# A change to a kernel

A Trainium2 kernel in raw Bass. Each change is traced through the code before it is run; then its result is given, and at the end why.

## The inputs

The reference program's inputs, by name, type and shape:

~~~text
x: float32 [32, 64, 128]
ctx_1024: float32 [32, 64, 128]
L0_xattn_Wq: float32 [128, 128]
L0_xattn_bq: float32 [128]
L0_xattn_Wk: float32 [128, 128]
L0_xattn_bk: float32 [128]
L0_xattn_Wv: float32 [128, 128]
L0_xattn_bv: float32 [128]
L0_xattn_Wo: float32 [128, 128]
L0_xattn_bo: float32 [128]
L0_ffn_w_gate: float32 [128, 8]
L0_ffn_w_g: float32 [8, 128, 176]
L0_ffn_w_u: float32 [8, 128, 176]
L0_ffn_w_d: float32 [8, 176, 128]
L1_xattn_Wq: float32 [128, 128]
L1_xattn_bq: float32 [128]
L1_xattn_Wk: float32 [128, 128]
L1_xattn_bk: float32 [128]
L1_xattn_Wv: float32 [128, 128]
L1_xattn_bv: float32 [128]
L1_xattn_Wo: float32 [128, 128]
L1_xattn_bo: float32 [128]
L1_ffn_gate_w: float32 [128, 8]
L1_ffn_W1: float32 [8, 128, 512]
L1_ffn_b1: float32 [8, 512]
L1_ffn_W2: float32 [8, 512, 128]
L1_ffn_b2: float32 [8, 128]
~~~

## The kernel

This version passes the check below. Parts that the changes do not touch are left out, as marked.

~~~python
import itertools
from contextlib import ExitStack
import numpy as np
import concourse.bass as bass
from concourse import mybir
F32 = mybir.dt.float32
F16 = mybir.dt.float16
BF16 = mybir.dt.bfloat16
U32 = mybir.dt.uint32
ALU = mybir.AluOpType
ACT = mybir.ActivationFunctionType
AX = mybir.AxisListType
P = 128
SEQ = 64
PER_TILE = P // SEQ
D = 128
HEADS = 16
HD = D // HEADS
PAIRS = HEADS // 2
QUADS = 4
QUAD = HEADS // QUADS
HALF = HEADS * SEQ // 2
VW = HD + 1
EXPERTS = 8
# ... lines 25 to 30 left out
K0 = 2 * STEPS0
LAG0 = 3
G = 4
EPS = 1e-5
WSCALE = 1024.0
ASCALE = 16.0
ROW = D + 4
SLOTS = 2048
ST = 256
MT = 23
LOADS = 4
FILLS = 16
SORT_PARTS = ((0, 4), (4, 8), (8, 10), (10, 12), (12, 14), (14, 15), (15, 16))
TABLE = 192
HI_ROW, LO_ROW, HI2_ROW = 0, 32, 64
# ... lines 46 to 48 left out
def build(nc, a, out):
    tokens = a["x"].shape[0] * a["x"].shape[1]
    TILES = tokens // P
    GROUPS = TILES // G
    GT = G * P
    with ExitStack() as ctx:
# ... lines 55 to 59 left out
        mv = sb("mean_var", [P, TILES, 2], F32)
        rstd = sb("rstd", [P, TILES], F32)
        mv_now = sb("mv_now", [P, 2 * G, 2], F32)
        act_warm = sb("act_warm", [P, 2], F32)
        zero_eps = sb("zero_eps", [P, 2], F32)
        b1_now = sb("b1_now", [P, STEPS1, MT], F32)
        minus_half = sb("minus_half", [P, 1], F32)
        stats = sb("stats", [P, 2 * G, 6], F32)
        wait_carrier = sb("wait_carrier", [P, 2], F32)
        ident = sb("ident", [P, P], F32)
        ident16 = sb("ident16", [P, P], F16)
        iota8 = sb("iota8", [P, EXPERTS], F32)
# ... lines 72 to 88 left out
        gate_w = sb("gate_w", [P, 2, 2, EXPERTS], F16)
        b2_rows = sb("b2_rows", [P, EXPERTS, D], F16)
# ... lines 91 to 119 left out
        b2_raw = q_T[0:33, :, :].rearrange("p i n -> p (i n)").bitcast(F32)[:, 0:EXPERTS * D].rearrange("p (e d) -> p e d", e=EXPERTS)
        b2_hi = q_T[0:33, 1, 0:EXPERTS * D].rearrange("p (e d) -> p e d", e=EXPERTS)
# ... lines 122 to 141 left out
        p_f = carve([2, 4 * P], F32)
# ... lines 143 to 149 left out
        xT32 = carve([2, GT], F32)
# ... lines 151 to 154 left out
        act_f = carve([4, GT], F32)
        gated = carve([4, GT], F32)
        hid = carve([4, 2, GT], F16)
        combT = carve([tokens], F16)
# ... lines 159 to 165 stand in the diff
        top_f = carve([TILES, 2], F32)
        diff = carve([TILES], F32)
        prob = carve([TILES, 2], F32)
        one_hot = carve([2, TILES, EXPERTS], F32)
        comb = carve([TILES, EXPERTS], F32)
        comb_words = used[0]
        comb16 = carve([TILES, P], F16)
# ... lines 173 to 178 left out
        place = carve([TILES, 2], F32).bitcast(U32)
# ... lines 180 to 189 left out
        xT_now = fx[:, 0, 0:2 * P].rearrange("p (n k) -> p n k", n=2)
        xs_T = fx[:, 1, :].bitcast(F16).rearrange("p (m i k) -> p m i k", m=2, i=2)
        hid1 = area[:, 2048:6144].bitcast(F16).rearrange("p (n i k) -> p n i k", n=8, i=2)
        ys = area[:, 6144:7168].rearrange("p (n h d) -> p n h d", n=4, h=2)
# ... lines 194 to 208 stand in the diff
        SUM = [F[1][f"sum{n}"] for n in range(GROUPS)]
# ... lines 210 to 213 left out
        w_out = [wg, wu, wd]
        chunks = [a["L1_ffn_W1"][e:e + 2].rearrange("e d f -> d e f") for e in range(0, EXPERTS, 2)]
        chunks += [a["L1_ffn_W2"][e:e + 2].rearrange("e (j p) d -> p (e j) d", p=P) for e in range(0, EXPERTS, 2)]
        CHUNK_STEPS = (2, 7, 12, 17)
        VALUES_AT = ((0,), (1,), (2, 3), (4, 5))
        PIECE_STEPS = (1, 3, 5, 7, 9, 11)
        PIECES = len(PIECE_STEPS)
        x_dram = a["x"].rearrange("b s d -> (b s) d").rearrange("(t p) d -> p t d", p=P)
# ... lines 222 to 321 left out
        def _(act):
# ... lines 323 to 354 left out
            def attention(l):
                q = A
                def step(t):
# ... lines 358 to 380 left out
                    if alive(t + 2):
                        for h in range(2):
                            act.wait_ge(q["fold"], 2 * T + 5 + h)
                            positive_wait(act, q["p_ps"], 2 * T + 1 + h)
                            nc.scalar.activation(probs[:, t % 2, h * HALF:(h + 1) * HALF], ps[:, 2 * (t % 2) + h, :], ACT.Exp,
                                                 scale=float(HD) ** -0.5 / ASCALE ** 2).then_inc(q["ex"], 1)
                    if alive(t + 1):
                        positive_wait(act, q["p_lop"], T)
                        nc.scalar.activation(p_f[:, (t + 1) % 2, :], ps[:, 5, :], ACT.Copy).then_inc(q["p_f"], 1)
                    if l == 1 and alive(t - 2):
                        rows_normalise(t - 2)
# ... lines 392 to 401 stand in the diff
                act.wait_ge(F[1]["nm"], j + 1)
                nc.scalar.activation(rows32[:, j, 0:D], x[:, j, :], ACT.Identity, bias=shift[:, j:j + 1], scale=rstd[:, j:j + 1]).then_inc(F[1]["xh"], 1)
            def turned_rows(j):
                q = F[1]
# ... lines 406 to 415 stand in the diff
                    if alive(t - 2):
                        rows_normalise(t - 2)
                    if alive(t - 3):
                        turned_rows(t - 3)
# ... lines 420 to 434 stand in the diff
                    if n < N0:
                        act.wait_ge(q["up"], n + 1)
                        positive_wait(act, q["gt"], n - 3)
                        nc.scalar.activation(act_f[:, n % 4, :], ps[:, n % 2, :], ACT.Silu, scale=1 / WSCALE).then_inc(q["act"], 1)
                    if n >= 1:
# ... lines 440 to 445 stand in the diff
                        nc.scalar.activation(w12[:, 0, c, :], w_stage[:, c % 2, :], ACT.Copy, scale=WSCALE).then_inc(s["ch_hi"], 1)
            def experts1():
                q = F[1]
                def slots_high(j):
                    act.wait_ge(q["slots_ps"], j + 1)
                    positive_wait(act, q["up"], 2 * j - 2)
                    nc.scalar.activation(xs_T[:, j % 2, 0, :], ps[:, 4 + j % 2, 0:ST], ACT.Copy).then_inc(q["xs_hi"], 1)
                def weigh(j):
                    act.wait_ge(q["down"], j + 1)
                    positive_wait(act, SO[j % 4], 32 * (j // 4))
                    nc.scalar.activation(ys[:, j % 4, :, :], ps[:, 6 + j % 2, 0:ST].rearrange("p (h d) -> p h d", h=2), ACT.Copy,
                                         scale=1 / WSCALE).then_inc(q["y"], 1)
# ... lines 458 to 497 left out
            for g in range(GROUPS):
# ... lines 499 to 503 left out
                    context_high(g + 2)
# ... lines 505 to 511 stand in the diff
            act.wait_ge(F[0]["res"], GROUPS)
            turned_queries(1, 0)
            for g in range(GROUPS):
                values_high(1, VALUES_AT[g][0])
                if g == 0:
                    act.wait_ge(F[0]["res"], GROUPS + 1)
# ... lines 518 to 526 left out
        def _(pool):
# ... lines 528 to 549 left out
            def attention(l):
                q = A
                def step(t):
                    T = TILES * l + t
                    if l == 1 and alive(t - 2):
                        j = t - 2
                        pool.wait_ge(s["ag"], j + 3 * TILES + 1)
                        nc.gpsimd.tensor_tensor(rstd[:, j:j + 1], mv[:, j, 1:2], minus_half[:, 0:1], ALU.pow).then_inc(s["rs"], 1)
# ... lines 558 to 567 stand in the diff
                        positive_wait(pool, q["mt_ps"], T + 2)
# ... lines 569 to 572 left out
                        nc.gpsimd.tensor_tensor(m_lo, m4, m_hi, ALU.subtract).then_inc(q["ml"], 1)
# ... lines 574 to 584 left out
            def scatter(t):
# ... lines 586 to 588 left out
                pool.wait_ge(q["place"], next(p for p, (t0, t1) in enumerate(SORT_PARTS) if t0 <= t < t1) + 1)
                pool.wait_ge(q["xh"], t + 1)
# ... lines 591 to 605 stand in the diff
                rstds(G * g, G, G * g, g % 2 * G)
# ... lines 607 to 613 stand in the diff
                nc.gpsimd.tensor_tensor(hid[:, n % 4, 1, :], gated[:, n % 4, :], hid[:, n % 4, 0, :],
                                        ALU.subtract).then_inc(q["lo"], 1)
                g, k = divmod(n - 6, STEPS0)
                if g >= 1 and k == 0:
                    rstds(G * (g - 1), G, G * (g - 1) + 2 * TILES)
                if g >= 1 and 1 <= k <= G:
# ... lines 620 to 636 left out
        def _(dve):
# ... lines 638 to 709 left out
            def attention(l):
# ... lines 711 to 729 left out
                def step(t):
# ... lines 731 to 739 left out
                    if alive(t - 1):
                        dve.wait_ge(q["o_ps"], T)
                        o = ps[:, 6, 0:PAIRS * PER_TILE * 2 * VW].rearrange("p (a b h v) -> p a b h v", b=2, h=2, v=VW)
                        nc.vector.reciprocal(rden[:, u, :].rearrange("p (a h) -> p a h", h=2), o[:, :, 0, :, HD]).then_inc(q["rd"], 1)
                        dve.wait_ge(q["rd"], T)
                        positive_wait(dve, q["ot_ps"], T - 2)
                        for b in range(PER_TILE):
                            rows = slice(64 * b, 64 * b + 64)
                            nc.vector.tensor_tensor(
# ... lines 749 to 780 stand in the diff
                        positive_wait(dve, q["ml"], T + 2)
# ... lines 782 to 784 left out
                    if alive(t - 1):
                        dve.wait_ge(q["y_ps"], T)
                        nc.vector.scalar_tensor_tensor(x[:, t - 1, :], ps[:, 7, P:2 * P], inv, x[:, t - 1, :], ALU.mult, ALU.add).then_inc(q["res"], 1)
# ... lines 788 to 814 left out
                nc.vector.tensor_copy(logits[:, r, :], ps[:, 7, c:c + n * EXPERTS].rearrange("p (t e) -> p t e", e=EXPERTS)).then_inc(q["lg"], 1)
# ... lines 816 to 822 left out
                nc.vector.tensor_copy(rows32[:, r, D:D + 2], top_i[:, r, 0:2]).then_inc(q["rk"], 1)
# ... lines 824 to 827 left out
                nc.vector.tensor_tensor(chosen16[:, r, :], pick[:, r, 0, :], pick[:, r, 1, :], ALU.add).then_inc(q["a16"], 1)
# ... lines 829 to 836 left out
                nc.vector.tensor_tensor(bases[:, (i + 1) % 2, :], ps[:, 7, 384:392], base, ALU.add).then_inc(q["bs"], 1)
# ... lines 838 to 842 left out
                    nc.vector.tensor_reduce(place[:, r, :], picked[:, 0:n, :, :], axis=AX.X, op=ALU.add).then_inc(q["place"], 1)
# ... lines 844 to 851 left out
                nc.vector.tensor_tensor(diff, top_v[:, :, 1], top_v[:, :, 0], ALU.subtract).then_inc(q["pr"], 1)
                dve.wait_ge(q["ex"], 1)
                nc.vector.tensor_scalar(diff, prob[:, :, 1], 1.0, None, ALU.add).then_inc(q["pr"], 1)
# ... lines 855 to 857 left out
                nc.vector.tensor_tensor(prob[:, :, 1], prob[:, :, 1], prob[:, :, 0], ALU.mult).then_inc(q["pr"], 1)
            def tile_table(q):
                over_e = lambda ap: ap.unsqueeze(1).broadcast_to([P, MT, EXPERTS])
                over_t = lambda ap: ap.unsqueeze(2).broadcast_to([P, MT, EXPERTS])
                nc.vector.tensor_tensor(counts, bases[:, len(SORT_PARTS) % 2, :], first_row, ALU.subtract).then_inc(q["rk"], 1)
# ... lines 863 to 866 left out
                nc.vector.tensor_reduce(tiles_of, spans, axis=AX.X, op=ALU.add).then_inc(q["rk"], 1)
                dve.wait_ge(q["rk"], next(rank_steps))
                nc.vector.tensor_tensor(spans, upto, tiles_of.unsqueeze(1).broadcast_to([P, EXPERTS, EXPERTS]), ALU.mult).then_inc(q["rk"], 1)
                dve.wait_ge(q["rk"], next(rank_steps))
                nc.vector.tensor_reduce(ends, spans, axis=AX.X, op=ALU.add).then_inc(q["rk"], 1)
                dve.wait_ge(q["rk"], next(rank_steps))
                nc.vector.tensor_tensor(passed, over_t(tile_id), over_e(ends), ALU.is_ge).then_inc(q["rk"], 1)
                dve.wait_ge(q["rk"], next(rank_steps))
                nc.vector.tensor_reduce(tile_e, passed, axis=AX.X, op=ALU.add).then_inc(q["rk"], 1)
                dve.wait_ge(q["rk"], next(rank_steps))
                nc.vector.tensor_scalar(expert_i, tile_e, EXPERTS - 1.0, None, ALU.min).then_inc(q["tbl"], 1)
                nc.vector.tensor_tensor(weighed, passed, over_e(tiles_of), ALU.mult).then_inc(q["rk"], 1)
                dve.wait_ge(q["rk"], next(rank_steps))
                nc.vector.tensor_reduce(tile_n, weighed, axis=AX.X, op=ALU.add).then_inc(q["rk"], 1)
                dve.wait_ge(q["rk"], next(rank_steps))
                nc.vector.scalar_tensor_tensor(tile_n, tile_n, -float(ST), tile_first, ALU.mult, ALU.add).then_inc(q["rk"], 1)
                dve.wait_ge(q["rk"], next(rank_steps))
                nc.vector.scalar_tensor_tensor(tile_row, tile_e, float(SLOTS), tile_n, ALU.mult, ALU.add).then_inc(q["rk"], 1)
                dve.wait_ge(q["rk"], next(rank_steps))
                nc.vector.tensor_scalar(row_i, tile_row, float(EXPERTS * SLOTS), None, ALU.min).then_inc(q["tbl"], 1)
                nc.vector.tensor_scalar(own_e, tile_e, EXPERTS - 1.0, lane, ALU.min, ALU.is_equal).then_inc(q["tbl"], 1)
            def chunk0_low(n):
                c, r = n // 2, slice(n % 2 * HID0 // 2, (n % 2 + 1) * HID0 // 2)
# ... lines 890 to 952 stand in the diff
                nc.vector.memset(wait_carrier[:, :], 0.0).then_inc(q["res"], 1)
                for n in range(N0):
                    dve.wait_ge(q["act"], n + 1)
                    nc.vector.scalar_tensor_tensor(act_f[:, n % 4, :], ps[:, 2 + n % 2, :], 1 / WSCALE, act_f[:, n % 4, :],
                                                   ALU.mult, ALU.mult).then_inc(q["t1"], 1)
                    dve.wait_ge(q["t1"], n + 1)
                    positive_wait(dve, q["lo"], n - 3)
                    nc.vector.tensor_tensor(gated[:, n % 4, :], ps[:, 4 + n % 2, :], act_f[:, n % 4, :], ALU.mult).then_inc(q["gt"], 1)
                    for h in range(2):
                        if (n - h) % K0 in CHUNK_STEPS:
                            c = 4 * ((n - h) // K0) + CHUNK_STEPS.index((n - h) % K0)
                            dve.wait_ge(s["ch_hi"], PIECES + c + 1)
# ... lines 965 to 970 stand in the diff
                q = F[0]
                dve.wait_ge(q["down"], STEPS0 * (g + 1))
                nc.vector.scalar_tensor_tensor(
                    x[:, G * g:G * g + G, :].rearrange("p t d -> p (t d)"), ps[:, 6 + g % 2, :], 1 / WSCALE,
                    x[:, G * g:G * g + G, :].rearrange("p t d -> p (t d)"), ALU.mult, ALU.add).then_inc(q["res"], 1)
# ... lines 976 to 989 left out
                    nc.vector.tensor_tensor(xs_T[:, j % 2, 1, :], ps[:, 4 + j % 2, 0:ST], xs_T[:, j % 2, 0, :], ALU.subtract).then_inc(q["xs_lo"], 1)
                    dve.wait_ge(LD[m], 16 * (j // LOADS + 1))
                    nc.vector.tensor_scalar(own[:, j % 2, :], slots32[:, m, :, D], tile_e[:, j:j + 1], -float(SLOTS), ALU.is_equal, ALU.mult).then_inc(q["rk"], 1)
                    dve.wait_ge(q["rk"], next(rank_steps))
                    nc.vector.tensor_tensor(to_now[:, j % 2, :], own[:, j % 2, :], slots32[:, m, :, D + 2], ALU.add).then_inc(q["rk"], 1)
                    dve.wait_ge(q["rk"], next(rank_steps))
                    nc.vector.tensor_tensor(to_row[:, j, :], to_now[:, j % 2, :], spare_row[:, j, :], ALU.min).then_inc(q["gate"], 1)
# ... lines 997 to 1013 left out
                        nc.vector.scalar_tensor_tensor(x[:, t, :], sums[:, 0, t, :], prob[:, t, 0:1], x[:, t, :], ALU.mult, ALU.add).then_inc(q["add"], 1)
# ... lines 1015 to 1018 left out
                        nc.vector.tensor_tensor(x[:, t0:t0 + 2, :], x[:, t0:t0 + 2, :], sums[:, 1, t0:t0 + 2, :], ALU.add).then_inc(q["add"], 1)
# ... lines 1020 to 1028 left out
            for g in range(GROUPS):
# ... lines 1030 to 1040 left out
                    nc.vector.tensor_copy(minus_ones[:, :], ones_raw).then_inc(s["ones"], 1)
# ... lines 1042 to 1048 stand in the diff
            residual0(GROUPS - 1)
# ... lines 1050 to 1060 left out
        def _(pe):
            def three(dst, lhs, rhs, start=True, stop=True, **kw):
                pe.matmul(dst, lhs[0], rhs[0], start=start, stop=False, **kw)
                pe.matmul(dst, lhs[0], rhs[1], start=False, stop=False, **kw)
                return pe.matmul(dst, lhs[1], rhs[0], start=False, stop=stop, **kw)
# ... lines 1066 to 1118 left out
            def attention(l):
# ... lines 1120 to 1123 left out
                def step(t):
# ... lines 1125 to 1152 left out
                    if alive(t - 1):
# ... lines 1154 to 1158 left out
                        pe.transpose(ps[:, 7, 0:P], o_n[:, (t - 1) % 2, :], ident[:, :]).then_inc(q["ot_ps"], 1)
                    if alive(t + 2):
                        v = t % 2
                        pe.wait_ge(q["mt"], T + 3)
                        for h in range(2):
                            r = slice(64 * h, 64 * h + 64)
# ... lines 1165 to 1179 stand in the diff
                    if l == 1 and t == -3:
# ... lines 1181 to 1189 left out
                    if alive(t):
# ... lines 1191 to 1194 left out
                        if l == 1 and alive(t - 3):
                            pe.wait_ge(F[1]["xt_hi"], t - 2)
                        if l == 0 and t == 0:
                            pe.wait_ge(s["bo"], 5)
                        for n in range(PAIRS):
                            w = PER_TILE * 2 * VW
# ... lines 1201 to 1206 stand in the diff
                        rows = slice(32 * n, 32 * n + 32)
                        qi, ki = ((0, 0), (0, 1), (1, 0))[i]
                        for b in range(PER_TILE):
                            tok = slice(P * t + SEQ * b, P * t + SEQ * b + SEQ)
                            mm = pe.matmul(ps[64 * b:64 * b + 64, 2 * v + n // 2, HALF // 2 * odd:HALF // 2 * (odd + 1)].rearrange("p (j k) -> p j k", j=QUAD),
# ... lines 1212 to 1225 left out
            def sort_step(t):
                q = F[1]
                i = part_ranked(t)
                if i is not None:
# ... lines 1230 to 1236 left out
                    for j in range(t0, t1):
                        mm = pe.matmul(ps[:, 7, 384:392], every16[:, :], chosen16[:, j, :], start=(j == t0), stop=(j == t1 - 1))
                    mm.then_inc(q["rk_ps"], 1)
                if alive(t - 3):
                    j = t - 3
                    pe.wait_ge(q["xt_hi"], j + 1)
                    pe.matmul(ps[:, 7, 320 + EXPERTS * (j % 4):328 + EXPERTS * (j % 4)], xT_now[:, j % 2, :], gate_raw[:, 1, :],
                              start=True, stop=True).then_inc(q["lg_ps"], 1)
            def sort_rows():
                for t in range(TILES + 1, TILES + 4):
                    bank7_read(t)
                    if alive(t - 3):
# ... lines 1249 to 1296 stand in the diff
                    mm = three(dst[:, r], (h[:, 0, r], h[:, 1, r]), w, start=first and t == 0, stop=last, skip_group_check=True)
                return mm
            def place0(n):
                i, k = divmod(n, K0)
                f = slice((k % STEPS0) * P, (k % STEPS0 + 1) * P)
                tok = slice(1024 * i + GT * (k // STEPS0), 1024 * i + GT * (k // STEPS0) + GT)
                return i, k, f, tok
            def gate_up(n):
                i, k, f, tok = place0(n)
                xs = (xTa[:, 0, tok], xTa[:, 1, tok])
                positive_wait(pe, F[0]["gt"], n - 1)
                three(ps[:, k % 2, :], (wg[:, 0, f], wg[:, 1, f]), xs)
                three(ps[:, 2 + k % 2, :], (wu[:, 0, f], wu[:, 1, f]), xs)
            def experts0():
                q = F[0]
                pe.wait_ge(q["ct_d"], 1)
                for n in range(N0 + LAG0):
                    if n < N0:
# ... lines 1315 to 1330 stand in the diff
                             (wd[:, 0, f * P:(f + 1) * P], wd[:, 1, f * P:(f + 1) * P]), f == 0, f == STEPS0 - 1).then_inc(q["down"], 1)
            def experts1():
                q = F[1]
                def turn(j):
                    pe.wait_ge(LD[j % LOADS], 16 * (j // LOADS + 1))
                    positive_wait(pe, q["xs_lo"], j - 1)
                    for h in range(2):
                        mm = pe.transpose(ps[:, 4 + j % 2, h * P:(h + 1) * P], slots32[:, j % LOADS, h, 0:D], ident[:, :])
# ... lines 1339 to 1350 left out
                def down(j, e):
# ... lines 1352 to 1355 left out
                    for f in range(STEPS1):
# ... lines 1357 to 1360 left out
                        for h in range(2):
                            r = slice((2 * (f % 2) + h) * P, (2 * (f % 2) + h + 1) * P)
                            mm = three(dst[h], (hid1[:, n % 8, 0, r], hid1[:, n % 8, 1, r]), w,
                                       start=False, stop=(f == STEPS1 - 1), skip_group_check=True)
                    mm.then_inc(q["down"], 1)
                pe.wait_ge(q["tbl"], 1)
                pe.wait_ge(s["ch_lo"], PIECES + 2 * len(chunks))
                pe.wait_ge(s["b2"], 51)
                experts = [pe.value_load(expert_i[0:1, 0:1], min_val=0, max_val=EXPERTS - 1)]
                pe.wait_ge(q["tbl"], 3)
                for f in range(STEPS1):
                    mm = pe.matmul(ps[:, 3, f * MT:(f + 1) * MT], b1_rows[:, f * P:(f + 1) * P], own_e[0:EXPERTS, :], start=True, stop=True)
                mm.then_inc(q["b1_ps"], 1)
                turn(0)
                turn(1)
                pe.wait_ge(q["b1"], 1)
# ... lines 1377 to 1390 left out
            for g in range(GROUPS):
# ... lines 1392 to 1396 left out
                    transpose_context(g + 2)
# ... lines 1398 to 1404 stand in the diff
            pe.wait_ge(F[0]["res"], GROUPS)
            turn_queries(1, 0)
            for g in range(GROUPS):
                project_values(1, VALUES_AT[g][0])
                if g == 0:
                    pe.wait_ge(F[0]["res"], GROUPS + 1)
# ... lines 1411 to 1422 left out
    two = np.zeros((P, P), np.float16)
    two[[0, 32]] = 1
# ... lines 1425 to 1437 left out
    earlier = (lane < np.arange(P)[None, :]).astype(np.float16)
# ... lines 1439 to 1455 left out
~~~

## The check

Each version is built for the chip and then run in the instruction-level simulator with its race detector on. The run must end, and the outputs must be finite and agree with the reference within bounds. A version can fail by a data race, a semaphore race, a deadlock, NaN or inf, wrong values, a read of memory that it has not written, or a refusal by the build. The simulator fills memory that was never written with NaN and refuses most reads of bytes that still belong to an earlier tile. The race detector takes semaphore waits and drains, with what follows from them, as order. Queue order serves between TensorE's matmuls and transposes, except in the row-tile case below; on another engine it does not order a compute instruction's write after an earlier compute instruction's read, whatever the distance. It also counts as data races, when nothing orders them, two engines on one PSUM bank and 32-partition quadrant, reads included; two matmuls from different row tiles of one tiling mode into one bank and quadrant; and two Pool instructions in which different Q7 cores both read or both write the same 16 partitions, the cores being counted from each operand's start partition. A wait on an engine's compute instruction covers its earlier compute instructions. Most reads of SBUF or PSUM bytes last written under another tensor's name are refused, padding included.

## Change 1, to the kernel above

~~~diff
--- before.py
+++ after.py
@@ -159,7 +159,7 @@
         fx = carve([GROUPS, G * P], F32)
         xTa = carve([2, tokens], F16)
         k_T = xTa
-        rows_now = [fx[:, 0, :], fx[:, 1, :], xT32[:, 0, :], xT32[:, 1, :]]
+        rows_now = [fx[:, g, :] for g in range(GROUPS)]
         logits = carve([TILES, EXPERTS], F32)
         top_v = carve([TILES, 8], F32)
         top_i = carve([TILES, 8], F32).bitcast(U32)
@@ -194,15 +194,16 @@
         ps = ctx.enter_context(nc.psum_tensor("ps", [P, 8, 512], F32))
         half_bank = [ps[:, b, :].bitcast(F16) for b in range(8)]
         m_bank = ps[:, 7, 2 * P:2 * P + P // 2].bitcast(BF16)
-        PARTS = ((0, 4), (4, 8), (8, 12), (12, 15), (15, 16))
-        part_bank = (0, 1, 2, 3, 5)
-        POOL_ROWS = 12
+        TURN_BANK = (0, 1, 7, 7)
+        def part_logit(p):
+            c = G * EXPERTS * (p % 2)
+            return ps[:, (4, 7)[p // 2], c:c + G * EXPERTS]
         s = sems("ld_x0 ld_x1 ld_x2 ld_x3 ld_c0 ld_c1 ld_c2 ld_c3 ld_w0 ld_w1 ld_k ld_s col_ps cols ids ones wt_ps wt_hi wt_lo ct_ps ct_hi ct_lo "
                  "small_hi small_lo zero st agg ag rs out_d ch0_in ch_in0 ch_in1 ch_hi ch_lo init bv bo_ps bo b2")
         KV = sems("k_ps k_hi k_lo v_ps v_hi v_lo kd0 kd1 xh xt_ps xt q_ps q_hi q_lo", "_kv")
         A = sems("s_half s_ps mx mh ml mt_ps mt fold ex p_ps p_hi p_f p_lo p_lop o_ps rd on ot_ps ot_hi ot_lo y_ps res", "_a")
         F = [sems("xh xt_ps xt_hi lg_ps lg top idx ex pr up act hi lo down "
-                  + ("xd xt_lo oh cb c16 ct_ps ct_a ct_d res t1 gt", "a16 rk_ps rk bs place tbl b1_ps b1 slots_ps xs_hi xs_lo gate y "
+                  + ("xt_lo oh cb c16 ct_ps ct_a ct_d res t1 gt", "a16 rk_ps rk bs place tbl b1_ps b1 slots_ps xs_hi xs_lo gate y "
                      "tok nm wq sc ld0 ld1 ld2 ld3 so0 so1 so2 so3 sum0 sum1 sum2 sum3 add")[l], f"_f{l}") for l in range(2)]
         LD = [F[1][f"ld{n}"] for n in range(LOADS)]
         SO = [F[1][f"so{n}"] for n in range(4)]
@@ -392,10 +393,10 @@
                     if l == 0 and t in PIECE_STEPS:
                         split_high(PIECE_STEPS.index(t))
                     if l == 0 and t == TILES - 3:
-                        routing_high(F[l], 0)
-                        routing_high(F[l], 1)
-                    if l == 0 and t == TILES - 2:
-                        routing_high(F[l], 2)
+                        routing_high(0)
+                        routing_high(1)
+                    if l == 0 and t == TILES - 1:
+                        choice_exp(0)
                 for t in range(-3, TILES + 1):
                     step(t)
             def rows_normalise(j):
@@ -406,10 +407,16 @@
                 act.wait_ge(q["xt_ps"], j + 1)
                 positive_wait(act, q["lg_ps"], j - 1)
                 nc.scalar.activation(xT_now[:, j % 2, :], ps[:, 6, 3 * P:4 * P], ACT.Copy).then_inc(q["xt_hi"], 1)
-            def routing_high(q, p):
-                t0, t1 = PARTS[p]
+            def routing_high(p):
+                q = F[0]
                 act.wait_ge(q["xt_ps"], p + 1)
-                nc.scalar.activation(xTa[:, 0, t0 * P:t1 * P], ps[:, part_bank[p], 0:(t1 - t0) * P], ACT.Copy).then_inc(q["xt_hi"], 1)
+                nc.scalar.activation(xTa[:, 0, p * GT:(p + 1) * GT], ps[:, TURN_BANK[p], :], ACT.Copy).then_inc(q["xt_hi"], 1)
+            def choice_exp(h):
+                q = F[0]
+                r = slice(8 * h, 8 * h + 8)
+                act.wait_ge(q["pr"], 4 * h + 1)
+                nc.scalar.activation(prob[:, r, 1], diff[:, r], ACT.Exp).then_inc(q["ex"], 1)
+                nc.scalar.activation(act_warm[:, h:h + 1], minus_half[:, :], ACT.Silu)
             def sort_rows():
                 q = F[1]
                 for t in range(TILES + 1, TILES + 4):
@@ -420,15 +427,6 @@
                 act.wait_ge(q["pr"], 1)
                 nc.scalar.activation(prob[:, :, 1], diff, ACT.Exp).then_inc(q["ex"], 1)
                 nc.scalar.activation(act_warm[:, 1:2], minus_half[:, :], ACT.Gelu)
-            def routing(l):
-                q = F[l]
-                routing_high(q, 3)
-                routing_high(q, 4)
-                act.wait_ge(q["pr"], 1)
-                nc.scalar.activation(prob[:, :, 1], diff, ACT.Exp).then_inc(q["ex"], 1)
-                nc.scalar.activation(act_warm[:, l:l + 1], minus_half[:, :], ACT.Silu)
-                act.wait_ge(q["ct_ps"], 2)
-                nc.scalar.activation(combT[:, tokens // 2:tokens], half_bank[7], ACT.Copy).then_inc(q["ct_a"], 1)
             def experts0():
                 q = F[0]
                 for n in range(N0 + 1):
@@ -440,6 +438,20 @@
                         act.wait_ge(q["gt"], n)
                         positive_wait(act, q["down"], n - 4)
                         nc.scalar.activation(hid[:, (n - 1) % 4, 0, :], gated[:, (n - 1) % 4, :], ACT.Copy).then_inc(q["hi"], 1)
+                    if n == 0:
+                        routing_high(2)
+                    if n == 3:
+                        routing_high(3)
+                    if n == 9:
+                        choice_exp(1)
+                    if n == 16:
+                        act.wait_ge(s["b2"], 32)
+                        act.wait_ge(s["zero"], 7)
+                        nc.scalar.activation(b2_rows[0:1, :, :], b2_raw[0:1, :, :], ACT.Copy, scale=WSCALE).then_inc(s["b2"], 1)
+                        nc.scalar.activation(b2_hi[32:33, :, :], b2_raw[32:33, :, :], ACT.Copy, scale=WSCALE).then_inc(s["b2"], 1)
+                    if n == 12:
+                        act.wait_ge(q["ct_ps"], 2)
+                        nc.scalar.activation(combT[:, tokens // 2:tokens], half_bank[7], ACT.Copy).then_inc(q["ct_a"], 1)
                     if n % K0 in CHUNK_STEPS:
                         c = 4 * (n // K0) + CHUNK_STEPS.index(n % K0)
                         act.wait_ge((s["ch_in0"], s["ch_in1"])[c % 2], 16 * (c // 2 + 1))
@@ -505,7 +517,6 @@
                 queries_high(0, g)
             weights_high(1)
             attention(0)
-            routing(0)
             experts0()
             for g in range(GROUPS):
                 keys_high(1, g)
@@ -558,10 +569,11 @@
                     if l == 0 and alive(t - 2):
                         j = t - 2
                         rstds(j, 1, j + TILES, j % 2)
-                        if j < POOL_ROWS:
-                            pool.wait_ge(s["rs"], j + (2 * l + 1) * TILES + 1)
-                            nc.gpsimd.tensor_scalar(rows_now[j // G][:, j % G * P:(j % G + 1) * P], x[:, j, :], mv[:, j, 0:1], rstd[:, j:j + 1],
-                                                    ALU.subtract, ALU.mult).then_inc(F[l]["xh"], 1)
+                        pool.wait_ge(s["rs"], j + TILES + 1)
+                        if j == 0:
+                            pool.wait_ge(KV["xt_ps"], GROUPS)
+                        nc.gpsimd.tensor_scalar(rows_now[j // G][:, j % G * P:(j % G + 1) * P], x[:, j, :], mv[:, j, 0:1], rstd[:, j:j + 1],
+                                                ALU.subtract, ALU.mult).then_inc(F[0]["xh"], 1)
                     if alive(t + 3):
                         v = (t + 3) % 2
                         pool.wait_ge(q["mx"], 2 * T + 8)
@@ -591,15 +603,6 @@
                 for c in range(2):
                     nc.gpsimd.indirect_dma_start(out=sorted_rows, out_offset=bass.IndirectOffsetOnAxis(ap=place[:, t, c:c + 1], axis=0),
                                                  in_=rows32[:, t, :].bitcast(U32), in_offset=None).then_inc(q["sc"], 16)
-            def output_bias_rows():
-                pool.wait_ge(s["b2"], 32)
-                nc.gpsimd.tensor_scalar(b2_rows[0:1, :, :], b2_raw[0:1, :, :], WSCALE, None, ALU.mult)
-                nc.gpsimd.tensor_scalar(b2_hi[32:33, :, :], b2_raw[32:33, :, :], WSCALE, None, ALU.mult).then_inc(s["b2"], 1)
-                pool.wait_ge(s["b2"], 33)
-                nc.gpsimd.tensor_scalar(b2_raw[32:33, :, :], b2_raw[32:33, :, :], WSCALE, None, ALU.mult).then_inc(s["b2"], 1)
-                pool.wait_ge(s["b2"], 34)
-                nc.gpsimd.tensor_tensor(b2_rows[32:33, :, :], b2_raw[32:33, :, :], b2_hi[32:33, :, :], ALU.subtract).then_inc(s["b2"], 1)
-                pool.wait_ge(s["b2"], 35)
             pool.wait_ge(s["zero"], 4)
             pool.wait_ge(s["ones"], 2)
             for g in range(GROUPS):
@@ -607,7 +610,6 @@
                 queries_normalise(g)
             attention(0)
             pool.wait_ge(s["rs"], 2 * TILES)
-            output_bias_rows()
             q = F[0]
             for n in range(N0):
                 pool.wait_ge(q["hi"], n + 1)
@@ -749,32 +751,30 @@
                                 o_n[rows, u, :].rearrange("p (a h v) -> p a h v", h=2, v=HD), o[rows, :, b, :, 0:HD],
                                 rden[rows, u, :].rearrange("p (a h o) -> p a h o", h=2, o=1).broadcast_to([64, PAIRS, 2, HD]),
                                 ALU.mult).then_inc(q["on"], 1)
+                    if l == 0 and t == TILES - 2:
+                        low(0)
                     if l == 0 and t == TILES - 1:
-                        low(F[l], 2)
+                        rank(0)
                     if l == 0 and t == TILES:
-                        rank(F[l], 1)
+                        combine(0)
                     if alive(t + 1):
                         dve.wait_ge(q["p_hi"], 2 * T + 3)
                         positive_wait(dve, q["o_ps"], T)
                         nc.vector.tensor_tensor(pT[:, (t + 1) % 2, 1, 0:4, :].rearrange("p a b -> p (a b)"), ps[:, 4, :],
                                                 pT[:, (t + 1) % 2, 0, 0:4, :].rearrange("p a b -> p (a b)"), ALU.subtract).then_inc(q["p_lo"], 1)
+                    if l == 0 and t == TILES - 2:
+                        low(1)
                     if alive(t - 2):
                         statistics(t - 2)
-                    if l == 0 and t == TILES - 2:
-                        low(F[l], 0)
-                    if l == 0 and t == TILES:
-                        normalise(l, TILES - 4)
-                        normalise(l, TILES - 3)
                     if alive(t - 1):
                         dve.wait_ge(q["ot_hi"], T)
                         positive_wait(dve, q["y_ps"], T - 2)
                         nc.vector.tensor_tensor(oT[:, u, 1, :], ps[:, 7, 0:P], oT[:, u, 0, :], ALU.subtract).then_inc(q["ot_lo"], 1)
-                    if l == 0 and t == TILES - 2:
-                        low(F[l], 1)
                     if l == 0 and t == TILES - 1:
-                        rank(F[l], 0)
+                        rank(1)
+                        choose_two(0)
                     if l == 0 and t == TILES:
-                        rank(F[l], 2)
+                        spread_gates()
                     if alive(t + 3):
                         v = (t + 3) % 2
                         dve.wait_ge(q["s_ps"], T + 4)
@@ -890,63 +890,60 @@
                 dve.wait_ge(s["ch_hi"], n + 1)
                 nc.vector.scalar_tensor_tensor(w_out[c][:, 1, r], w_stage0[c][:, r], WSCALE, w_out[c][:, 0, r],
                                                ALU.mult, ALU.subtract).then_inc(s["ch_lo"], 1)
-            def routing(l):
-                q = F[l]
-                normalise(l, TILES - 2)
-                normalise(l, TILES - 1)
-                low(q, 3)
-                low(q, 4)
-                rank(q, 3)
-                rank(q, 4)
-                dve.wait_ge(q["top"], TILES)
-                nc.vector.tensor_tensor(diff, top_v[:, :, 1], top_v[:, :, 0], ALU.subtract).then_inc(q["pr"], 1)
-                dve.wait_ge(q["idx"], TILES)
-                nc.vector.tensor_copy(top_f, top_i[:, :, 0:2]).then_inc(q["idx"], 1)
-                dve.wait_ge(q["idx"], TILES + 1)
+            def choose_two(h):
+                q = F[0]
+                r = slice(8 * h, 8 * h + 8)
+                dve.wait_ge(q["top"], 8 * h + 8)
+                nc.vector.tensor_tensor(diff[:, r], top_v[:, r, 1], top_v[:, r, 0], ALU.subtract).then_inc(q["pr"], 1)
+                dve.wait_ge(q["idx"], 9 * h + 8)
+                nc.vector.tensor_copy(top_f[:, r, :], top_i[:, r, 0:2]).then_inc(q["idx"], 1)
+                dve.wait_ge(q["idx"], 9 * h + 9)
                 dve.wait_ge(s["init"], 80)
                 for c in range(2):
-                    nc.vector.tensor_tensor(one_hot[:, c, :, :], iota8[:, :].unsqueeze(1).broadcast_to([P, TILES, EXPERTS]),
-                                            top_f[:, :, c:c + 1].broadcast_to([P, TILES, EXPERTS]), ALU.is_equal).then_inc(q["oh"], 1)
-                dve.wait_ge(q["ex"], 1)
-                nc.vector.tensor_scalar(diff, prob[:, :, 1], 1.0, None, ALU.add).then_inc(q["pr"], 1)
-                dve.wait_ge(q["pr"], 2)
-                nc.vector.reciprocal(prob[:, :, 0], diff).then_inc(q["pr"], 1)
-                dve.wait_ge(q["pr"], 3)
-                nc.vector.tensor_tensor(prob[:, :, 1], prob[:, :, 1], prob[:, :, 0], ALU.mult).then_inc(q["pr"], 1)
-                dve.wait_ge(q["pr"], 4)
-                dve.wait_ge(q["oh"], 2)
+                    nc.vector.tensor_tensor(one_hot[:, c, r, :], iota8[:, :].unsqueeze(1).broadcast_to([P, 8, EXPERTS]),
+                                            top_f[:, r, c:c + 1].broadcast_to([P, 8, EXPERTS]), ALU.is_equal).then_inc(q["oh"], 1)
+            def combine(h):
+                q = F[0]
+                r = slice(8 * h, 8 * h + 8)
+                dve.wait_ge(q["ex"], h + 1)
+                nc.vector.tensor_scalar(diff[:, r], prob[:, r, 1], 1.0, None, ALU.add).then_inc(q["pr"], 1)
+                dve.wait_ge(q["pr"], 4 * h + 2)
+                nc.vector.reciprocal(prob[:, r, 0], diff[:, r]).then_inc(q["pr"], 1)
+                dve.wait_ge(q["pr"], 4 * h + 3)
+                nc.vector.tensor_tensor(prob[:, r, 1], prob[:, r, 1], prob[:, r, 0], ALU.mult).then_inc(q["pr"], 1)
+                dve.wait_ge(q["pr"], 4 * h + 4)
+                dve.wait_ge(q["oh"], 4 * h + 2)
                 for c in range(2):
-                    nc.vector.tensor_tensor(one_hot[:, c, :, :], one_hot[:, c, :, :],
-                                            prob[:, :, c:c + 1].broadcast_to([P, TILES, EXPERTS]), ALU.mult).then_inc(q["oh"], 1)
-                dve.wait_ge(q["oh"], 4)
-                nc.vector.tensor_tensor(comb, one_hot[:, 0, :, :], one_hot[:, 1, :, :], ALU.add).then_inc(q["cb"], 1)
-                dve.wait_ge(q["cb"], 1)
+                    nc.vector.tensor_tensor(one_hot[:, c, r, :], one_hot[:, c, r, :],
+                                            prob[:, r, c:c + 1].broadcast_to([P, 8, EXPERTS]), ALU.mult).then_inc(q["oh"], 1)
+                dve.wait_ge(q["oh"], 4 * h + 4)
+                nc.vector.tensor_tensor(comb[:, r, :], one_hot[:, 0, r, :], one_hot[:, 1, r, :], ALU.add).then_inc(q["cb"], 1)
+                dve.wait_ge(q["cb"], h + 1)
                 for col in (HI_ROW, HI2_ROW):
-                    nc.vector.tensor_copy(comb16[:, :, col:col + EXPERTS], comb).then_inc(q["c16"], 1)
-                dve.wait_ge(q["c16"], 2)
-                nc.vector.tensor_tensor(comb16[:, :, LO_ROW:LO_ROW + EXPERTS], comb, comb16[:, :, HI_ROW:HI_ROW + EXPERTS],
+                    nc.vector.tensor_copy(comb16[:, r, col:col + EXPERTS], comb[:, r, :]).then_inc(q["c16"], 1)
+                dve.wait_ge(q["c16"], 3 * h + 2)
+                nc.vector.tensor_tensor(comb16[:, r, LO_ROW:LO_ROW + EXPERTS], comb[:, r, :], comb16[:, r, HI_ROW:HI_ROW + EXPERTS],
                                         ALU.subtract).then_inc(q["c16"], 1)
+            def spread_gates():
+                q = F[0]
                 dve.wait_ge(q["ct_ps"], 1)
-                nc.vector.tensor_copy(combT[:, 0:tokens // 2], half_bank[6]).then_inc(q["ct_d"], 1)
-            def normalise(l, t):
-                dve.wait_ge(s["rs"], t + (1 + (2 * l + 1) * TILES))
-                nc.vector.tensor_scalar(rows_now[t // G][:, t % G * P:(t % G + 1) * P], x[:, t, :], mv[:, t, 0:1], rstd[:, t:t + 1],
-                                        ALU.subtract, ALU.mult).then_inc(F[l]["xd"], 1)
-            def rank(q, p):
-                t0, t1 = PARTS[p]
-                dve.wait_ge(q["lg_ps"], p + 1)
-                nc.vector.tensor_scalar(logits[:, t0:t1, :], ps[:, part_bank[p], 0:(t1 - t0) * EXPERTS].rearrange("p (t e) -> p t e", e=EXPERTS),
+                nc.vector.tensor_copy(combT[:, 0:tokens // 2], half_bank[5]).then_inc(q["ct_d"], 1)
+            def rank(p):
+                q = F[0]
+                r = slice(G * p, G * p + G)
+                dve.wait_ge(q["lg_ps"], 2 * (p // 2) + 2)
+                nc.vector.tensor_scalar(logits[:, r, :], part_logit(p).rearrange("p (t e) -> p t e", e=EXPERTS),
                                         1 / WSCALE, None, ALU.mult).then_inc(q["lg"], 1)
                 dve.wait_ge(q["lg"], p + 1)
-                for t in range(t0, t1):
+                for t in range(G * p, G * p + G):
                     nc.vector.max(top_v[:, t, :], logits[:, t, :]).then_inc(q["top"], 1)
-                for t in range(t0, t1):
+                for t in range(G * p, G * p + G):
                     dve.wait_ge(q["top"], t + 1)
                     nc.vector.max_index(top_i[:, t, :], top_v[:, t, :], logits[:, t, :]).then_inc(q["idx"], 1)
-            def low(q, p):
-                t0, t1 = PARTS[p]
+            def low(p):
+                q = F[0]
                 dve.wait_ge(q["xt_hi"], p + 1)
-                nc.vector.tensor_tensor(xTa[:, 1, t0 * P:t1 * P], ps[:, part_bank[p], 0:(t1 - t0) * P], xTa[:, 0, t0 * P:t1 * P],
+                nc.vector.tensor_tensor(xTa[:, 1, p * GT:(p + 1) * GT], ps[:, TURN_BANK[p], :], xTa[:, 0, p * GT:(p + 1) * GT],
                                         ALU.subtract).then_inc(q["xt_lo"], 1)
             def experts0():
                 q = F[0]
@@ -965,6 +962,21 @@
                             r = slice(h * M1, (h + 1) * M1)
                             nc.vector.scalar_tensor_tensor(w12[:, 1, c, r], w_stage[:, c % 2, r], WSCALE, w12[:, 0, c, r],
                                                            ALU.mult, ALU.subtract).then_inc(s["ch_lo"], 1)
+                    if n == 1:
+                        low(2)
+                    if n == 4:
+                        low(3)
+                    if n == 6:
+                        rank(2)
+                    if n == 9:
+                        rank(3)
+                        choose_two(1)
+                    if n == 10:
+                        combine(1)
+                    if n == 18:
+                        dve.wait_ge(s["b2"], 34)
+                        nc.vector.scalar_tensor_tensor(b2_rows[32:33, :, :], b2_raw[32:33, :, :], WSCALE, b2_hi[32:33, :, :],
+                                                       ALU.mult, ALU.subtract).then_inc(s["b2"], 1)
                     if n > STEPS0 and (n - 4) % STEPS0 == 0:
                         residual0(n // STEPS0 - 1)
             def residual0(g):
@@ -1042,7 +1054,6 @@
                 queries_low(0, g)
             weights_low(1)
             attention(0)
-            routing(0)
             experts0()
             keys_low(1, 0)
             keys_low(1, 1)
@@ -1165,15 +1176,11 @@
                             pe.matmul(ps[:, 2 * v + h, :], m_T[r, v, :], minus_ones[r, :], start=False, stop=True,
                                       skip_group_check=True).then_inc(q["fold"], 1)
                     if l == 0 and t == TILES - 3:
-                        turn_part(l, 0)
-                        turn_part(l, 1)
-                    if l == 0 and t == TILES - 2:
-                        turn_part(l, 2)
-                    if l == 0 and t == TILES - 1:
-                        part_logits(l, 0)
-                        part_logits(l, 1)
+                        turn_part(0)
+                        turn_part(1)
                     if l == 0 and t == TILES:
-                        part_logits(l, 2)
+                        gate_up(1)
+                        turn_gates(0)
                     if alive(t + 3):
                         pe.wait_ge(q["s_half"], T + 4)
                         scores(t + 3, (t + 3) % 2, 1).then_inc(q["s_ps"], 1)
@@ -1201,6 +1208,12 @@
                             mm = three(ps[:, 6, n * w:(n + 1) * w].rearrange("p (b v) -> p b v", b=PER_TILE), (pT[:, t % 2, 0, n, :], pT[:, t % 2, 1, n, :]),
                                        [vals[:, i, t, :, n, :, :].rearrange("p b h v -> p b (h v)") for i in range(2)])
                         mm.then_inc(q["o_ps"], 1)
+                    if l == 0 and t == TILES - 2:
+                        part_logits(0)
+                        part_logits(1)
+                    if l == 0 and t == TILES - 1:
+                        pe.wait_ge(s["ch_lo"], PIECES)
+                        gate_up(0)
                 def scores(t, v, odd):
                     for first, i in ((0, 0), (0, 1), (2, 0), (0, 2), (2, 1), (2, 2)):
                         n = first + odd
@@ -1249,48 +1262,39 @@
                         turn_row(t - 3)
                     sort_step(t)
                 bank7_read(TILES + 4)
-            def turn_part(l, p):
-                q = F[l]
-                t0, t1 = PARTS[p]
+            def turn_part(p):
+                q = F[0]
                 if p < 2:
-                    pe.wait_ge(A["ex"], 2 * TILES * l + 2 * (TILES - 1))
-                elif p < 4:
-                    pe.wait_ge(A["ex"], 2 * TILES * (l + 1))
+                    pe.wait_ge(A["ex"], 2 * (TILES - 1))
+                elif p == 2:
+                    pe.wait_ge(A["res"], TILES)
                 else:
-                    pe.wait_ge(A["p_f"], TILES * (l + 1))
-                for t in range(t0, t1):
-                    if t < POOL_ROWS:
-                        pe.wait_ge(q["xh"], t + 1)
-                    else:
-                        pe.wait_ge(q["xd"], t - POOL_ROWS + 1)
-                    mm = pe.transpose(ps[:, part_bank[p], (t - t0) * P:(t - t0 + 1) * P], rows_now[t // G][:, t % G * P:(t % G + 1) * P], ident[:, :])
+                    pe.wait_ge(q["xt_lo"], 3)
+                for t in range(G * p, G * p + G):
+                    pe.wait_ge(q["xh"], t + 1)
+                    mm = pe.transpose(ps[:, TURN_BANK[p], t % G * P:(t % G + 1) * P], rows_now[p][:, t % G * P:(t % G + 1) * P], ident[:, :])
                 mm.then_inc(q["xt_ps"], 1)
-            def part_logits(l, p):
-                q = F[l]
-                t0, t1 = PARTS[p]
+            def part_logits(p):
+                q = F[0]
                 pe.wait_ge(s["small_lo"], 1)
-                pe.wait_ge(q["xt_lo"], p + 1)
-                for t in range(t0, t1):
+                if p < 2:
+                    pe.wait_ge(A["p_lo"], TILES)
+                pe.wait_ge(q["xt_lo"], 2 * (p // 2) + 2)
+                for t in range(G * p, G * p + G):
                     r = slice(t * P, (t + 1) * P)
-                    mm = three(ps[:, part_bank[p], (t - t0) * EXPERTS:(t - t0 + 1) * EXPERTS], (xTa[:, 0, r], xTa[:, 1, r]),
-                               (gate_w[:, l, 0, :], gate_w[:, l, 1, :]))
+                    mm = three(part_logit(p)[:, t % G * EXPERTS:(t % G + 1) * EXPERTS], (xTa[:, 0, r], xTa[:, 1, r]),
+                               (gate_w[:, 0, 0, :], gate_w[:, 0, 1, :]))
                 mm.then_inc(q["lg_ps"], 1)
-            def routing(l):
-                q = F[l]
-                turn_part(l, 3)
-                turn_part(l, 4)
-                part_logits(l, 3)
-                part_logits(l, 4)
-                pe.wait_ge(q["lg"], 4)
-                pe.wait_ge(s["ch_lo"], PIECES)
-                gate_up(0)
-                gate_up(1)
-                pe.wait_ge(q["c16"], 3)
-                for t in range(TILES):
-                    c = (t % 8) * P
-                    mm = pe.transpose(half_bank[6 + t // 8][:, c:c + P], comb16[:, t, :], ident16[:, :])
-                    if t % 8 == 7:
-                        mm.then_inc(q["ct_ps"], 1)
+            def turn_gates(h):
+                q = F[0]
+                pe.wait_ge(q["c16"], 3 * h + 3)
+                if h == 0:
+                    pe.wait_ge(A["p_f"], TILES)
+                else:
+                    pe.wait_ge(q["lg"], 4)
+                for t in range(8 * h, 8 * h + 8):
+                    mm = pe.transpose(half_bank[5 + 2 * h][:, t % 8 * P:(t % 8 + 1) * P], comb16[:, t, :], ident16[:, :])
+                mm.then_inc(q["ct_ps"], 1)
             def down(dst, h, w, first, last):
                 for t in range(G):
                     r = slice(t * P, (t + 1) * P)
@@ -1315,16 +1319,25 @@
                         _, k, f, tok = place0(n)
                         if n >= 2:
                             gate_up(n)
-                        if n == K0:
-                            pe.wait_ge(q["ct_a"], 1)
                         positive_wait(pe, q["gt"], n - 1)
                         pe.matmul(ps[:, 4 + k % 2, :], expert_rows[:, f], combT[:, tok], start=True, stop=True).then_inc(q["up"], 1)
+                        if n == 0:
+                            turn_part(2)
+                        if n == 3:
+                            turn_part(3)
+                        if n == 6:
+                            part_logits(2)
+                            part_logits(3)
+                        if n == 12:
+                            turn_gates(1)
                     elif n > N0:
                         project_keys(1, n - N0 - 1)
                     if n >= LAG0:
                         j = n - LAG0
                         pe.wait_ge(q["lo"], j + 1)
                         g, f = divmod(j, STEPS0)
+                        if f == 0 and g == 1:
+                            pe.wait_ge(q["ct_a"], 1)
                         if f == 0 and g >= 2:
                             pe.wait_ge(q["res"], g)
                         down(ps[:, 6 + g % 2, :], hid[:, j % 4, :, :],
@@ -1398,7 +1411,6 @@
                 project_queries(0, g)
             transpose_weights(1)
             attention(0)
-            routing(0)
             experts0()
             project_keys(1, 2)
             project_keys(1, 3)
~~~

### Trace

1. Hunks in order.
- `rows_now` becomes the four `fx` groups; it was `fx` 0 and 1 plus `xT32`.
- `PARTS`, `part_bank` and `POOL_ROWS` go. `TURN_BANK` = (0,1,7,7) and `part_logit` (bank 4 or 7, column 0 or 32) come. `xd` goes.
- ACT: `routing_high(0..1)` at t=13, `choice_exp(0)` at t=15. `routing` goes. In `experts0`: parts 2 and 3 at n=0 and 3, exp at 9, `combT` upper half at 12, b2 rows at 16.
- Pool: all rows normalised in attention with a wait on `KV["xt_ps"]`; `output_bias_rows` goes.
- DVE: `low`, `rank`, `choose_two`, `combine` and `spread_gates` are halved and moved; b2 low row at n=18.
- PE: `turn_part(0)` and `turn_part(1)` at t=13, `part_logits(0)` and `part_logits(1)` at t=14, `gate_up(0)` at t=15, `gate_up(1)` and `turn_gates(0)` at t=16, the rest inside `experts0`. The `ct_a` wait moves to the first `down` of g=1.

2. Banks 0 and 1 for turned rows. Could tile 14's scores still be there at PE t=13? `turn_part(0)` waits `A["ex"]` >= 30, which is two exps for each of tiles 0..14. Tile 15 uses v=1, banks 2 and 3. The rows need `xh` 1..8, given by Pool at t=9 at the latest. ACT copies at t=13; DVE `low(0)` and `low(1)` at t=14 wait `xt_hi` 1 and 2.

3. Bank 4 for logits at PE t=14. The last bank 4 probabilities are tile 15's. `part_logits` waits `A["p_lo"]` >= 16, the DVE read of bank 4 in step 14, which itself waited `p_hi` >= 31. It also waits `xt_lo` >= 2. DVE gives p_lo 16 between `low(0)` and `low(1)`, and neither needs PE's tail of step 14, so there is no cycle. Each logit group of three matmuls ends before the next start flag, so the cleared bits harm nothing.

4. Early `gate_up`. `gate_up(0)` writes banks 0 and 2. Bank 0 was read before xt_lo 2. Bank 2 held tile 15's scores, whose exp feeds the probabilities behind p_lo 16. `gate_up(1)` writes 1 and 3: bank 1 was read before xt_lo 2. Bank 3 needs ex 32; the transposes of tile 15's upper half are in left-out lines, but `turn_gates` and tile 15's `o_ps` work need that half, and PE issues it in step 14. The matmuls read `xTa` tokens 0..511, both halves of which are final. `k_T` is the same memory, but its last readers are the DMAs that fill `keys`; PE waited for them (`kd0`, `kd1`) before its scores, and the last scores (tile 15), issued at PE t=12, precede the copies.

5. Gate chain of the first half, does it cycle? DVE t=15: `rank(0)` waits lg_ps 2 (PE t=14), then `rank(1)`, then `choose_two(0)`: top 8, idx 8, idx 9, pr 1, oh 2. ACT ends t=15 with `choice_exp(0)` on pr 1. DVE t=16: `combine(0)` waits ex 1, takes pr to 4, oh to 4, cb 1, c16 to 3. Before it, `on` for tile 15 has been incremented, so PE's o transpose passes. PE then runs `gate_up(1)` (positive_wait on 0) and `turn_gates(0)` on c16 3. DVE's later `spread_gates` gets ct_ps 1; `ot_lo` comes before it and, beside earlier work such as y_ps 14, needs PE's transpose and ACT. The y matmul follows on PE. No cycle.

6. Bank 5. `turn_gates(0)` waits `p_f` >= 16, ACT's copy of bank 5 for tile 15 in step 14. `spread_gates` reads it. `up` for n=1 writes bank 5 without any gt wait, yet `experts0` opens with `pe.wait_ge(q["ct_d"], 1)`, which covers the read. `up` for n=0 into bank 4 follows c16 3, later on DVE than `rank(1)`.

7. Bank 7 in `experts0`. n=0: `turn_part(2)` waits `A["res"]` 16, DVE's last bank 7 read. ACT n=0 copies (xt_hi 3), DVE n=1 subtracts (xt_lo 3). PE n=3: `turn_part(3)` waits xt_lo 3. PE reached it with gt 2, given before `low(2)`; DVE needs up to act 2 for that. ACT n=3 copies, DVE n=4 gives xt_lo 4. PE n=6: logits of both parts on xt_lo 4, lg_ps 4. DVE ranks at 6 and 9. PE n=12: `turn_gates(1)` waits c16 6 and lg 4, so no logits read is left. Meanwhile `down` of g=0 is in bank 6, whose last DVE read is before res 16.

8. Second-half counts: idx 9+8=17, then 18. pr: 5 from `choose_two(1)`, matching `4 * h + 1`; combine waits 6, 7, 8. oh waits 6 and 8. c16 waits 5 and ends at 6. `choice_exp(1)` at ACT n=9 follows its own act 10, which is all that DVE n=9 needs. ACT n=12 takes ct_ps 2.

9. The moved `ct_a` wait. Bank 7 is first written by `down` at n=STEPS0+3. K0 must exceed 17 for `CHUNK_STEPS`, so STEPS0 >= 9 and that trip is n >= 12; inside n=12 the turn stands before the down. The wait also precedes n=K0, where the upper `combT` is first read. It closes for any such STEPS0.

10. `fx` reuse. Rows j=0 at Pool t=2 wait `KV["xt_ps"]` 4 and follow `mx` waits, behind which DVE waited on PE's scores; earlier PE reads of fx are covered. Row j=8 comes later still.

11. Does Pool reach j=15? `alive(t - 2)` needs t=17, while the ACT loop ends at 16. Pool's loop bound is left out. The printed `pool.wait_ge(s["rs"], 2 * TILES)` after attention shows rstd of tile 15 is produced by then; if it comes from this branch, xh 16 does too. A separate tail would leave PE waiting for ever on xh 16. This stays open.

12. b2. `b2_raw` takes 1024 fp32, the first 2048 fp16 columns of q_T; `b2_hi` is in plane 1, apart if a plane is 2048 wide. ACT: 32 to 34; DVE waits 34, gives 35; the 51 of `experts1` still adds up with one DMA. Value: raw times 1024 minus high, same as before. The operands of each instruction share partition 32 on DVE; ACT's row 0 and row 32 are legal. Layer 1 rewrites q_T after `res` GROUPS, later than DVE n=18.

13. `act.wait_ge(s["zero"], 7)`: the increments are left out. So is the queue that issues the last b2 DMA; if it stood ahead of chunk 3's load, ACT n=17 would starve before DVE n=18 gives 35. No printed line shows this.

14. `act_warm[:, 1:2]` is now written by `choice_exp(1)` and again by layer 1's Gelu. Between them ACT waits on work that waited on later ACT increments, so the two writes are ordered. `diff`, `prob` and `comb` halves are disjoint, and the carved buffers follow one another.

15. The printed bank, semaphore and data chains all close. The riskiest new access is `up` n=1 into bank 5 after `spread_gates`, closed by `pe.wait_ge(q["ct_d"], 1)`. The remaining risk is a hang from unseen Pool or DMA lines. The forecast is a pass.

Verdict before the run: it passes the check (chance of passing: 71 in 100).

### Result

The version passed the check. It also gave the right result on a Trainium2 chip.

## Why change 1 passed

A near version failed with a data race:

~~~text
RaceCondition: Serialization hazard (Pool instruction with Q7 core 2 reading SBUF partitions 32-47 then Pool instruction with Q7 core 0 reading SBUF partitions 32-47): the earlier instruction is Pool instruction #142 and engine Pool is only synchronized with Pool instructions through #139 when the current instruction issues; two Q7 cores both reading, or both writing, the same 16 SBUF partitions at the same time can corrupt data and hang the Pool engine (seen on trn2 hardware). Make the Pool engine wait for the earlier instruction's completion before it issues the current one.
Earlier instruction:
[cut]
~~~

From that version to this one (the hunks that bear on the fault; 2 others are left out):

~~~diff
--- before.py
+++ after.py
@@ -446,4 +445,9 @@
                     if n == 9:
                         choice_exp(1)
+                    if n == 16:
+                        act.wait_ge(s["b2"], 32)
+                        act.wait_ge(s["zero"], 7)
+                        nc.scalar.activation(b2_rows[0:1, :, :], b2_raw[0:1, :, :], ACT.Copy, scale=WSCALE).then_inc(s["b2"], 1)
+                        nc.scalar.activation(b2_hi[32:33, :, :], b2_raw[32:33, :, :], ACT.Copy, scale=WSCALE).then_inc(s["b2"], 1)
                     if n == 12:
                         act.wait_ge(q["ct_ps"], 2)
@@ -600,17 +604,4 @@
                     nc.gpsimd.indirect_dma_start(out=sorted_rows, out_offset=bass.IndirectOffsetOnAxis(ap=place[:, t, c:c + 1], axis=0),
                                                  in_=rows32[:, t, :].bitcast(U32), in_offset=None).then_inc(q["sc"], 16)
-            def output_bias_rows(n):
-                if n == 0:
-                    pool.wait_ge(s["b2"], 32)
-                    nc.gpsimd.tensor_scalar(b2_rows[0:1, :, :], b2_raw[0:1, :, :], WSCALE, None, ALU.mult).then_inc(s["b2"], 1)
-                if n == 1:
-                    pool.wait_ge(s["b2"], 33)
-                    nc.gpsimd.tensor_scalar(b2_hi[32:33, :, :], b2_raw[32:33, :, :], WSCALE, None, ALU.mult).then_inc(s["b2"], 1)
-                if n == 2:
-                    pool.wait_ge(s["b2"], 34)
-                    nc.gpsimd.tensor_scalar(b2_raw[32:33, :, :], b2_raw[32:33, :, :], WSCALE, None, ALU.mult).then_inc(s["b2"], 1)
-                if n == 3:
-                    pool.wait_ge(s["b2"], 35)
-                    nc.gpsimd.tensor_tensor(b2_rows[32:33, :, :], b2_raw[32:33, :, :], b2_hi[32:33, :, :], ALU.subtract).then_inc(s["b2"], 1)
             pool.wait_ge(s["zero"], 4)
             pool.wait_ge(s["ones"], 2)
@@ -625,6 +616,4 @@
                 nc.gpsimd.tensor_tensor(hid[:, n % 4, 1, :], gated[:, n % 4, :], hid[:, n % 4, 0, :],
                                         ALU.subtract).then_inc(q["lo"], 1)
-                if n in BIAS_STEPS:
-                    output_bias_rows(BIAS_STEPS.index(n))
                 g, k = divmod(n - 6, STEPS0)
                 if g >= 1 and k == 0:
@@ -985,4 +974,8 @@
                     if n == 10:
                         combine(1)
+                    if n == 18:
+                        dve.wait_ge(s["b2"], 34)
+                        nc.vector.scalar_tensor_tensor(b2_rows[32:33, :, :], b2_raw[32:33, :, :], WSCALE, b2_hi[32:33, :, :],
+                                                       ALU.mult, ALU.subtract).then_inc(s["b2"], 1)
                     if n > STEPS0 and (n - 4) % STEPS0 == 0:
                         residual0(n // STEPS0 - 1)
~~~

The place most open to failure is the output-bias split, whose low row lives on partition 32. Here `b2_hi[32:33, :, :]` is written by `nc.scalar.activation` and the low row by `nc.vector.scalar_tensor_tensor`, ordered by `dve.wait_ge(s["b2"], 34)`. Neither engine has Q7 cores, and the printed Pool compute instructions left in `experts0`'s loop start at partition 0.

The near version put the bias work in Pool's expert loop. The message names core 2, then core 0, reading partitions 32-47. A 128-partition operand from 0 gives 32-47 to core 2; an operand `b2_raw[32:33, :, :]` gives them to core 0. The pair is likely the `hid[:, n % 4, 1, :]` subtraction and the `b2_hi` `tensor_scalar` behind it. That one waited only `s["b2"]` 33, from the first bias instruction, issued before the subtraction.

The kernel before the change also ran partition-32 Pool operands, but `pool.wait_ge(s["rs"], 2 * TILES)` stood ahead of the block, `pool.wait_ge(s["b2"], 33)` and 34 stood inside, and `pool.wait_ge(s["b2"], 35)` closed it before the first `hid` subtraction.

The deciding rule comes from the message: two Q7 cores may not both read the same 16 partitions unless Pool waits for the earlier instruction.

The trace in hindsight. The forecast was right, but the Q7 hazard was never tested: step 1 notes that `output_bias_rows` goes, and step 12 checks the new rows' counts and values without asking what the move off Pool removes. Steps 2 to 9 decided it by tracing banks and counts.

Step 8 is false in "which is all that DVE n=9 needs": that trip also has `positive_wait(dve, q["lo"], n - 3)`, value 6, and `rank(3)` needs `lg_ps` 4; both come from earlier work, so no cycle follows.

Steps 4, 10, 11, 12 and 13 lean on left-out lines. The pass settles that Pool supplies `xh` 16, that `zero` reaches 7, and that the last b2 load does not starve ACT.

To carry over. When small-row work on a nonzero start partition is placed among full-height Pool instructions, count Q7 cores from each operand's start and find the Pool wait or explicit drain that covers every earlier instruction it collides with; when such work leaves Pool, check that its replacement waits keep the data order.
